# Layernorm, then 16-head attention and sign-weight projection summed with the input

A Trainium2 kernel in Tile, and a series of changes to it. Each change is traced through the code, then its result is given.

The kernel normalises x, projects queries, keys and values with fp32 operands split into hi and lo F32R parts, and runs attention over 16 batches, four groups of four heads each. Keys for all groups stay in `KB`, one 64-row half per parity with 48 data rows, 16 rows of ones and a zeroed opposite half. Queries rotate through three `QBS` tiles whose rows 48 and 49 of each half carry the negated row maximum. `m_unit` computes scores and takes row maxima ahead of time, `s_unit` recomputes the scores and exponentiates them on ScalarE, and `av_unit` accumulates values and the softmax sum into `avp`. An agenda of steps interleaves layernorm, projections, the feed-forward product and normalisation with this loop; `InOrder` keeps each engine in program order, and Tile places semaphores and slots.

## The reference

~~~python
import numpy as np
import jax
import jax.numpy as jnp
def _softmax(x, axis=-1):
    return jax.nn.softmax(x, axis=axis)
def _gelu(x):
    return jax.nn.gelu(x, approximate=True)
def _silu(x):
    return jax.nn.silu(x)
def _sigmoid(x):
    return jax.nn.sigmoid(x)
def _layernorm(x, axis=-1, eps=1e-05):
    m = jnp.mean(x, axis=axis, keepdims=True)
    v = jnp.var(x, axis=axis, keepdims=True)
    return (x - m) / jnp.sqrt(v + eps)
def _scatter_add(tgt, idx, src, axis=0):
    return tgt.at[idx].add(src)
def _segment_sum(src, seg, n):
    return jax.ops.segment_sum(src, seg, n)
kernel_name = 'mk_prb_d1_jaxref_r4_e641d0'
def setup_inputs(seed: int=0):
    np.random.seed(seed)
    _w = jnp.asarray
    def _L0_attn_setup():
        import jax, jax.numpy as jnp
        import numpy as np
        B, S, H, NH = (1, 1024, 256, 16)
        DH = H // NH
        def _split_heads(x):
            b, s, h = x.shape
            return jnp.transpose(x.reshape(b, s, NH, DH), (0, 2, 1, 3))
        key = jax.random.key(seed)
        ks = jax.random.split(key, 9)
        sc = 0.02
        return {'queries': jax.random.normal(ks[0], (B, S, H), jnp.float32), 'keys': jax.random.normal(ks[1], (B, S, H), jnp.float32), 'values': jax.random.normal(ks[2], (B, S, H), jnp.float32), 'Wq_w': jax.random.normal(ks[3], (H, H), jnp.float32) * sc, 'Wq_b': jax.random.normal(ks[4], (H,), jnp.float32) * sc, 'Wk_w': jax.random.normal(ks[5], (H, H), jnp.float32) * sc, 'Wk_b': jax.random.normal(ks[6], (H,), jnp.float32) * sc, 'Wv_w': jax.random.normal(ks[7], (H, H), jnp.float32) * sc, 'Wv_b': jax.random.normal(ks[8], (H,), jnp.float32) * sc}
    _L0_attn_in = _L0_attn_setup()
    def _L0_ffn_setup():
        import jax, jax.numpy as jnp
        import numpy as np
        MAX_VAL = 100.0
        key = jax.random.key(seed)
        k1, k2, k3 = jax.random.split(key, 3)
        B, S, D_IN, D_OUT = (4, 2048, 256, 256)
        x = jax.random.normal(k1, (B, S, D_IN), dtype=jnp.float32)
        weights = jax.random.normal(k2, (D_OUT, D_IN), dtype=jnp.float32)
        scale = jnp.ones((D_OUT,), dtype=jnp.float32)
        bias = jax.random.normal(k3, (D_OUT,), dtype=jnp.float32)
        return {'x': x, 'weights': weights, 'scale': scale, 'bias': bias}
    _L0_ffn_in = _L0_ffn_setup()
    _d = {'L0_attn_queries': _L0_attn_in['queries'], 'L0_attn_keys': _L0_attn_in['keys'], 'L0_attn_values': _L0_attn_in['values'], 'L0_attn_Wq_w': _L0_attn_in['Wq_w'], 'L0_attn_Wq_b': _L0_attn_in['Wq_b'], 'L0_attn_Wk_w': _L0_attn_in['Wk_w'], 'L0_attn_Wk_b': _L0_attn_in['Wk_b'], 'L0_attn_Wv_w': _L0_attn_in['Wv_w'], 'L0_attn_Wv_b': _L0_attn_in['Wv_b'], 'L0_ffn_weights': _L0_ffn_in['weights'], 'L0_ffn_scale': _L0_ffn_in['scale'], 'L0_ffn_bias': _L0_ffn_in['bias']}
    _x0 = _d['L0_attn_queries']
    _d['L0_attn_queries'] = jax.random.normal(jax.random.fold_in(jax.random.key(seed), 1), (16, 1024, 256), dtype=_x0.dtype)
    del _x0
    return _d
def reference(L0_attn_queries, L0_attn_keys, L0_attn_values, L0_attn_Wq_w, L0_attn_Wq_b, L0_attn_Wk_w, L0_attn_Wk_b, L0_attn_Wv_w, L0_attn_Wv_b, L0_ffn_weights, L0_ffn_scale, L0_ffn_bias):
    def _L0_attn_ref(queries, keys, values, Wq_w, Wq_b, Wk_w, Wk_b, Wv_w, Wv_b):
        import jax, jax.numpy as jnp
        import numpy as np
        B, S, H, NH = (1, 1024, 256, 16)
        DH = H // NH
        def _split_heads(x):
            b, s, h = x.shape
            return jnp.transpose(x.reshape(b, s, NH, DH), (0, 2, 1, 3))
        q = jax.nn.relu(queries @ Wq_w.T + Wq_b)
        k = jax.nn.relu(keys @ Wk_w.T + Wk_b)
        v = jax.nn.relu(values @ Wv_w.T + Wv_b)
        qh, kh, vh = (_split_heads(q), _split_heads(k), _split_heads(v))
        score = jnp.einsum('bhsd,bhtd->bhst', qh, kh) / jnp.sqrt(jnp.float32(DH))
        attn = jax.nn.softmax(score, axis=-1)
        a = jnp.einsum('bhst,bhtd->bhsd', attn, vh)
        a = jnp.transpose(a, (0, 1, 3, 2)).reshape(q.shape[0], q.shape[1], q.shape[2])
        return a + queries
    def _L0_ffn_ref(x, weights, scale, bias):
        import jax, jax.numpy as jnp
        import numpy as np
        MAX_VAL = 100.0
        w = (weights >= 0.0).astype(x.dtype) * 2.0 - 1.0
        y = jnp.einsum('bsi,oi->bso', x, w)
        y = y * scale + bias
        y = jnp.clip(y, -MAX_VAL, MAX_VAL)
        return y
    x = L0_attn_queries
    xn = _layernorm(x, axis=-1)
    x = x + _L0_attn_ref(xn, L0_attn_keys, L0_attn_values, L0_attn_Wq_w, L0_attn_Wq_b, L0_attn_Wk_w, L0_attn_Wk_b, L0_attn_Wv_w, L0_attn_Wv_b) + _L0_ffn_ref(xn, L0_ffn_weights, L0_ffn_scale, L0_ffn_bias)
    return x
_drawn_inputs = setup_inputs
def setup_inputs(seed=0):
    import zlib
    import numpy as np
    out = dict(_drawn_inputs(seed))
    spreads = {'L0_ffn_scale': (1.0, 0.2)}
    factors = {'L0_attn_keys': 8.0,
     'L0_attn_values': 8.0,
     'L0_attn_Wq_w': 8.0,
     'L0_attn_Wq_b': 8.0,
     'L0_attn_Wk_w': 8.0,
     'L0_attn_Wk_b': 55.889,
     'L0_attn_Wv_w': 8.0,
     'L0_attn_Wv_b': 64.0}
    for name, (base, spread) in spreads.items():
        noise = np.random.default_rng([zlib.crc32(name.encode()), seed]).standard_normal(out[name].shape)
        drawn = base * np.exp(spread * noise) if base else spread * noise
        out[name] = jnp.asarray(drawn.astype(out[name].dtype))
    for name, factor in factors.items():
        out[name] = (out[name] * factor).astype(out[name].dtype)
    return out
~~~

## The kernel

This version passes the check below.

~~~python
from contextlib import ExitStack
import concourse.bass as bass
import concourse.tile as tile
from concourse import mybir
from concourse.masks import make_identity
from concourse._compat import with_exitstack
F32 = mybir.dt.float32
F32R = mybir.dt.float32r
AF = mybir.ActivationFunctionType
ALU = mybir.AluOpType
AX = mybir.AxisListType
PSUM = bass.MemoryType.PSUM
DRAM = bass.MemoryType.DRAM
P = 128
LEAD = 10
EXTRA = 4
PATTERN = "DSMSMSSADCSMSMSSA"
RAMP = "DSMSMSSADCSMSMSSMA"
AV_LAG = 1
class InOrder:
    def __init__(self, tc, engine):
        self._tc, self._engine = tc, engine
    def __getattr__(self, name):
        method = getattr(self._engine, name)
        def call(*args, **kwargs):
            return self._tc.keep_in_program_order(method(*args, **kwargs))
        return call
@with_exitstack
def kernel_body(
    ctx: ExitStack,
    tc: tile.TileContext,
    x_in: bass.AP,
    keysT: bass.AP,
    valuesT: bass.AP,
    wqT: bass.AP,
    bq: bass.AP,
    wkT: bass.AP,
    bk: bass.AP,
    wvT: bass.AP,
    bv: bass.AP,
    wfT: bass.AP,
    fscale: bass.AP,
    fbias: bass.AP,
    out: bass.AP,
    NB: int,
):
    nc = tc.nc
    S = 1024
    H = 256
    NH = 16
    DH = 16
    HALF = 512
    NTT = S // P
    NG = NH // 4
    NHG = NB * NG * 2
    NSTEP = NHG * NTT
    RMAX = 3 * DH
    RALL = RMAX + 2
    cp = ctx.enter_context(tc.tile_pool(name="cp", bufs=1))
    ld = ctx.enter_context(tc.tile_pool(name="ld", bufs=2))
    wk = ctx.enter_context(tc.tile_pool(name="wk", bufs=2))
    pr_ = ctx.enter_context(tc.tile_pool(name="probs", bufs=10))
    dr = ctx.enter_context(tc.tile_pool(name="dr", bufs=2, space=DRAM))
    ps = ctx.enter_context(tc.tile_pool(name="ps", bufs=3, space=PSUM))
    psm = ctx.enter_context(tc.tile_pool(name="psm", bufs=2, space=PSUM))
    psa = ctx.enter_context(tc.tile_pool(name="psa", bufs=1, space=PSUM))
    pe = InOrder(tc, nc.tensor)
    ve = InOrder(tc, nc.vector)
    ac = InOrder(tc, nc.scalar)
    sy = InOrder(tc, nc.sync)
    po = InOrder(tc, nc.gpsimd)
    ident = cp.tile([P, P], F32, name="ident")
    make_identity(nc, ident)
    pick_z = cp.tile([P, 4 * DH], F32, name="pick_z")
    pick_n = cp.tile([P, 4 * DH], F32, name="pick_n")
    def make_picks():
        cols = ident.rearrange("k (j r) -> k j r", r=32)
        for t, src in (
            (pick_z, cols[:, :, DH : DH + 1].to_broadcast([P, 4, DH])),
            (pick_n, cols[:, :, 0:DH]),
        ):
            po.tensor_copy(t.rearrange("k (j d) -> k j d", d=DH), src)
    nhalf = cp.tile([P, 4], F32, name="nhalf")
    po.memset(nhalf, -0.5)
    def column(src, name):
        t = cp.tile([P, 2], F32, name=name)
        sy.dma_start(t, src.rearrange("(m p) -> p m", p=P))
        return t
    def load_x(b, e, queue):
        t = ld.tile([P, 4, H], F32, name="xres", bufs=4)
        queue.dma_start(
            t, x_in[b, e * HALF : (e + 1) * HALF, :].rearrange("(p jj) c -> p jj c", jj=4)
        )
        return t
    def fetch_w(src, raw):
        sy.dma_start(raw, src.rearrange("(k p) o -> p k o", p=P))
    def fetch_T(src, e, raw):
        sy.dma_start(
            raw, src.rearrange("(k p) s -> p k s", p=P)[:, :, e * HALF : (e + 1) * HALF]
        )
    def split(raw, hi, lo, hi_eng, lo_eng):
        for k in range(2):
            (hi_eng.copy if hi_eng is ac else hi_eng.tensor_copy)(hi[k], raw[:, k])
            lo_eng.tensor_tensor(lo[k], raw[:, k], hi[k].bitcast(F32), ALU.subtract)
        return hi, lo
    def halves(t):
        return [t[:, 0], t[:, 1]]
    def spare():
        t = pr_.tile([P, HALF], F32R, name="pt")
        return t
    PRODS = ((0, 0), (0, 1), (1, 0))
    def proj_T(w, xT, bias, m, dst, engs):
        acc = ps.tile([P, HALF], F32, name="ps")
        n = 0
        for a, c in PRODS:
            for k in range(2):
                pe.matmul(
                    acc,
                    w[a][k][:, m * P : (m + 1) * P],
                    xT[c][k],
                    start=(n == 0),
                    stop=(n == 5),
                )
                n += 1
        hi_eng, lo_eng = engs
        q32 = wk.tile([P, HALF], F32, name="q32")
        ac.activation(q32, acc, AF.Relu, bias=bias[:, m : m + 1])
        if hi_eng is ac:
            ac.activation(dst[:, 0], acc, AF.Relu, bias=bias[:, m : m + 1])
        elif hi_eng is ve:
            ve.tensor_scalar(dst[:, 0], acc, bias[:, m : m + 1], 0.0, ALU.add, ALU.max)
        else:
            hi_eng.tensor_copy(dst[:, 0], q32)
        lo_eng.tensor_tensor(dst[:, 1], q32, dst[:, 0].bitcast(F32), ALU.subtract)
    SEG_Q = (0, 1, 0)
    SEG_K = (0, 0, 1)
    KB = cp.tile([P, 2, 2, 2, 2, 2, HALF], F32R, name="KB")
    V = cp.tile([P, NTT, NH, DH + 1], F32, name="V")
    avp = psa.tile([P, HALF], F32, name="avp")
    QBS = [cp.tile([P, 2, 2, HALF], F32R, name=f"QB{i}") for i in range(3)]
    k_hl = dr.tile([2, 2, H, HALF], F32, name="k_hl", bufs=1)
    x_tiles = {}
    def k_proj(e, m, engs=(po, po), stored=(0, 1)):
        kk = wk.tile([P, 2, HALF], F32R, name="qsp", bufs=3)
        proj_T(WkT, kT[e], bkc, m, kk, engs)
        for h in stored:
            hl_store(k_hl[:, e], kk, m, h)
        return kk
    def hl_store(dst, src, m, h):
        r0 = m * P + h * 64
        sy.dma_start(
            dst[:, r0 : r0 + 64].rearrange("l p s -> p l s"),
            src[h * 64 : (h + 1) * 64].bitcast(F32),
        )
    def expand(dst, src, g, halves_, seg_of):
        for par in range(2):
            r0 = g * 64 + par * 32
            for seg in range(3):
                r = par * 64 + seg * DH
                sy.dma_start(
                    dst(r, par).bitcast(F32),
                    src[seg_of[seg], halves_, r0 : r0 + 32].rearrange(
                        "e (d pr) s -> d e (pr s)", pr=2
                    ),
                )
    def kb_load(g, e0=0, e1=2):
        def dst(r, par):
            return KB[r : r + DH, par, g // 2, e0:e1, g % 2].rearrange(
                "d e pr s -> d e (pr s)"
            )
        expand(dst, k_hl, g, slice(e0, e1), SEG_K)
    def zero_rows(g):
        for e in range(2):
            for par in range(2):
                po.memset(
                    KB[64 - par * 64 : 128 - par * 64, par, g // 2, e, g % 2].bitcast(F32), 0.0
                )
    def sel_tile(seg_of):
        t = pr_.tile([P, 2, 2, P], F32R, name="pt")
        ve.memset(t.bitcast(F32), 0.0)
        cols = ident[:, 0:64].rearrange("k (par d pr) -> k par d pr", par=2, pr=2)
        for pr in range(2):
            for seg in range(3):
                ve.tensor_copy(
                    t[:, pr, seg_of[seg]].rearrange("k (par r) -> k par r", par=2)[
                        :, :, seg * DH : (seg + 1) * DH
                    ],
                    cols[:, :, :, pr],
                )
        return t
    def spread(sel, pr, hl):
        acc = ps.tile([P, HALF], F32, name="ps")
        for part in range(2):
            pe.matmul(acc, sel[:, pr, part], hl[:, part], start=(part == 0), stop=(part == 1))
        return acc
    def k_spread(e, kk):
        for pr in range(2):
            acc = spread(sel_k, pr, kk)
            ac.copy(KB[0:RMAX, 0, 0, e, 0, pr], acc[0:RMAX])
            ve.tensor_copy(KB[64 : 64 + RMAX, 1, 0, e, 0, pr], acc[64 : 64 + RMAX])
    def q_spread(qsp):
        QB[0, 0] = QBS[0]
        for pr in range(2):
            acc = spread(sel_q, pr, qsp)
            if pr == 0:
                ac.copy(QBS[0][:, 0, pr], acc)
            else:
                ve.tensor_copy(QBS[0][:, 0, pr], acc)
    def pad_tile(value):
        t = pr_.tile([DH, HALF], F32, name="pt")
        po.memset(t, value)
        return t
    def pad_keys(ones):
        for par in range(2):
            sy.dma_start(
                KB[par * 64 + RMAX : (par + 1) * 64, par]
                .rearrange("r m e g pr s -> r (m e g pr) s")
                .bitcast(F32),
                ones.unsqueeze(1).to_broadcast([DH, 16, HALF]),
            )
    def pad_queries(i, zeros=None):
        if zeros is None:
            zeros = wk.tile([DH, HALF], F32, name="avs")
            po.memset(zeros, 0.0)
        for par in range(2):
            sy.dma_start(
                QBS[i][par * 64 + RMAX : (par + 1) * 64]
                .rearrange("r e pr s -> r (e pr) s")
                .bitcast(F32),
                zeros.unsqueeze(1).to_broadcast([DH, 4, HALF]),
            )
    def ln_stats(b, e, jj):
        bx = boxes.setdefault((b, e), {})
        if jj == 0:
            bx["st"] = wk.tile([P, 4, 6], F32, name="bnst")
        ve.bn_stats(bx["st"][:, jj], x_tiles[b, e][:, jj])
    def ln_scale(b, e):
        bx = boxes[b, e]
        mv = wk.tile([P, 4, 2], F32, name="bnmv")
        for jj in range(4):
            ve.bn_aggr(mv[:, jj], bx["st"][:, jj])
        vpe = wk.tile([P, 4], F32, name="vpe")
        po.tensor_scalar(vpe, mv[:, :, 1], 1e-5, None, ALU.add)
        rs = wk.tile([P, 4], F32, name="rs")
        po.tensor_tensor(rs, vpe, nhalf, ALU.pow)
        bx["ln"] = mv, rs
    def ln_apply(b, e, jj, eng):
        mv, rs = boxes[b, e]["ln"]
        eng.tensor_scalar(
            boxes[b, e]["xn"][:, jj],
            x_tiles[b, e][:, jj],
            mv[:, jj, 0:1],
            rs[:, jj : jj + 1],
            ALU.subtract,
            ALU.mult,
        )
    def transposed(xn, xT, k, hi_eng, lo_eng):
        tp = ps.tile([P, HALF], F32, name="ps")
        for jj in range(4):
            pe.transpose(tp[:, jj * P : (jj + 1) * P], xn[:, jj, k * P : (k + 1) * P], ident)
        src = tp
        if lo_eng is po:
            src = wk.tile([P, HALF], F32, name="q32")
            ac.copy(src, tp)
        if hi_eng is ac:
            ac.copy(xT[:, 0, k], tp)
        else:
            hi_eng.tensor_copy(xT[:, 0, k], src)
        lo_eng.tensor_tensor(xT[:, 1, k], src, xT[:, 0, k].bitcast(F32), ALU.subtract)
    def ffn(xT, y, hb):
        acc = ps.tile([P, 2, H], F32, name="ps")
        for j2 in range(2):
            jj = hb * 2 + j2
            n = 0
            for c in range(2):
                for k in range(2):
                    pe.matmul(
                        acc[:, j2],
                        xT[:, c, k, jj * P : (jj + 1) * P],
                        WfT[:, k],
                        start=(n == 0),
                        stop=(n == 3),
                    )
                    n += 1
        ve.tensor_tensor(
            y[:, hb * 2 : hb * 2 + 2],
            acc,
            fsc.unsqueeze(1).to_broadcast([P, 2, H]),
            ALU.mult,
        )
    def residual(b, e, xn, y):
        xt = x_tiles[b, e]
        po.tensor_tensor(y, y, fbi.unsqueeze(1).to_broadcast([P, 4, H]), ALU.add)
        po.tensor_scalar(y, y, -100.0, 100.0, ALU.max, ALU.min)
        po.tensor_tensor(xt, xt, xn, ALU.add)
        po.tensor_tensor(xt, xt, y, ALU.add)
    q_hl = {}
    QB = {}
    def qb_load(b, g, e0=0, e1=2):
        QB[b, g] = QBS[(b * NG + g) % 3]
        def dst(r, par):
            return QB[b, g][r : r + DH, e0:e1].rearrange("d e pr s -> d e (pr s)")
        expand(dst, q_hl[b], g, slice(e0, e1), SEG_Q)
    agenda = {}
    def at(step, fn, *args):
        agenda.setdefault(step, []).append((fn, args))
    def run_due(step):
        for k in sorted(agenda):
            if k <= step:
                for fn, args in agenda.pop(k):
                    fn(*args)
    boxes = {}
    def st_stats(b, e):
        for jj in range(4):
            ln_stats(b, e, jj)
        ln_scale(b, e)
    def st_apply(b, e, eng=po):
        bx = boxes[b, e]
        bx["xn"] = wk.tile([P, 4, H], F32, name="xn")
        bx["xT"] = wk.tile([P, 2, 2, HALF], F32R, name="xT")
        for jj in range(4):
            ln_apply(b, e, jj, eng)
    def st_trans(b, e, k, engs=(po, po)):
        transposed(boxes[b, e]["xn"], boxes[b, e]["xT"], k, *engs)
    def st_proj(b, e, m, engs=(po, po), stored=(0, 1)):
        xT = boxes[b, e]["xT"]
        qsp = wk.tile([P, 2, HALF], F32R, name="qsp", bufs=3)
        parts = [[xT[:, c, k] for k in range(2)] for c in range(2)]
        proj_T(WqT, parts, bqc, m, qsp, engs)
        if b not in q_hl:
            q_hl[b] = dr.tile([2, 2, H, HALF], F32, name="q_hl")
        for h in stored:
            hl_store(q_hl[b][:, e], qsp, m, h)
        boxes[b, e]["qsp", m] = qsp
        return qsp
    def st_store(b, e, m):
        sy.dma_start(
            q_hl[b][:, e, m * P : (m + 1) * P].rearrange("l p s -> p l s"),
            boxes[b, e].pop(("qsp", m)).bitcast(F32),
        )
    def st_ffn(b, e, hb):
        bx = boxes[b, e]
        if hb == 0:
            bx["y"] = wk.tile([P, 4, H], F32, name="y", bufs=1)
        ffn(bx["xT"], bx["y"], hb)
    def st_res(b, e):
        residual(b, e, boxes[b, e]["xn"], boxes[b, e]["y"])
    v32s = {}
    def vprep(e, hb):
        vt = vT[e]
        acc = ps.tile([P, 2, H], F32, name="ps")
        for j2 in range(2):
            tt = hb * 2 + j2
            n = 0
            for c, a in PRODS:
                for k in range(2):
                    pe.matmul(
                        acc[:, j2],
                        vt[c][k][:, tt * P : (tt + 1) * P],
                        WvT[a][k],
                        start=(n == 0),
                        stop=(n == 5),
                    )
                    n += 1
        v32 = wk.tile([P, 2, H], F32, name="q32")
        ac.copy(v32, acc)
        po.tensor_tensor(v32, v32, bvr.unsqueeze(1).to_broadcast([P, 2, H]), ALU.add)
        t0 = e * 4 + hb * 2
        v32s[t0] = v32
    def vrelu(e, hb):
        t0 = e * 4 + hb * 2
        ac.activation(
            V[:, t0 : t0 + 2, :, 0:DH],
            v32s.pop(t0).rearrange("p t (h d) -> p t h d", d=DH),
            AF.Relu,
        )
    def m_unit(nm, part):
        hg, t = divmod(nm, NTT)
        bg, e = divmod(hg, 2)
        b, g = divmod(bg, NG)
        pr, jj = divmod(t, 4)
        if t == 0 and part == 0:
            mts[hg] = wk.tile([P, 2, 2, 4, 2], F32, name="mt")
        t_q = QB[b, g]
        mp = psm.tile([P, 2, HALF], F32, name="mp")
        for par in range(2):
            rows = slice(0, P) if bg == 0 else slice(par * 64, par * 64 + RMAX)
            pe.matmul(
                mp[:, par],
                t_q[rows, e, pr, jj * P : (jj + 1) * P],
                KB[rows, par, g // 2, part, g % 2, pr],
                start=True,
                stop=True,
            )
        ve.tensor_reduce(mts[hg][:, :, pr, jj, part], mp, AX.X, ALU.max)
    mts = {}
    def row_max(hg):
        mt = mts.pop(hg)
        m1 = wk.tile([P, 16], F32, name="m1")
        ve.tensor_reduce(m1, mt.rearrange("p a c j t -> p (a c j) t"), AX.X, ALU.max)
        return m1
    def c_path(hg, m1):
        bg, e = divmod(hg, 2)
        b, g = divmod(bg, NG)
        tp = ps.tile([16, P], F32, name="ps")
        pe.transpose(tp, m1, ident)
        ch = wk.tile([16, 2, P], F32R, name="ch")
        ac.mul(ch[:, 0], tp, -1.0)
        ve.scalar_tensor_tensor(
            ch[:, 1], tp, -1.0, ch[:, 0].bitcast(F32), ALU.mult, ALU.subtract
        )
        for par in range(2):
            for part in range(2):
                row = par * 64 + RMAX + part
                sy.dma_start(
                    QB[b, g][row : row + 1, e]
                    .rearrange("o pr (jj p) -> o (pr jj) p", p=P)
                    .bitcast(F32),
                    ch[par * 8 : (par + 1) * 8, part].bitcast(F32),
                )
    probs = {}
    def s_unit(n, j):
        hg, t = divmod(n, NTT)
        bg, e = divmod(hg, 2)
        b, g = divmod(bg, NG)
        pr, par = divmod(j, 2)
        sp = ps.tile([P, HALF], F32, name="ps")
        pe.matmul(
                sp,
                KB[:, par, g // 2, t // 4, g % 2, pr, (t % 4) * P : (t % 4 + 1) * P],
                QB[b, g][:, e, pr],
                start=True,
                stop=True,
            )
        pt = pr_.tile([P, HALF], F32, name="pt")
        ac.activation(pt, sp, AF.Exp, scale=0.25)
        probs[n, j] = pt
    def av_unit(n):
        hg, t = divmod(n, NTT)
        g = (hg // 2) % NG
        for j in reversed(range(4)):
            pe.matmul(
                    avp[j * 32 : j * 32 + DH + 1],
                    V[:, t, g * 4 + j, :],
                    probs.pop((n, j)),
                    start=(t == 0),
                    stop=(t == NTT - 1),
                    tile_position=(0, j * 32),
                )
    avs = {}
    numer = {}
    rzb = {}
    def av_evac(hg):
        bg, e = divmod(hg, 2)
        if e == 0:
            avs[bg] = wk.tile([P, S], F32, name="avs")
        ac.copy(
            avs[bg][:, e * HALF : (e + 1) * HALF].rearrange("q (p jj) -> q jj p", jj=4),
            avp.rearrange("q (jj p) -> q jj p", jj=4),
        )
    def norm_gather(bg):
        b, g = divmod(bg, NG)
        m, gp = divmod(g, 2)
        a = avs.pop(bg)
        if gp == 0:
            numer[b, m] = wk.tile([P, S], F32, name="numer", bufs=1)
            rzb[b, m] = wk.tile([P, S], F32, name="rzb", bufs=1)
        nt = numer[b, m]
        z = wk.tile([P, 32], F32, name="z")
        for j in range(4):
            sy.dma_start(
                z[j * 32 : (j + 1) * 32],
                a[j * 32 + DH : j * 32 + DH + 1].rearrange("o (q s) -> o q s", s=32),
            )
        for j in range(4):
            r = gp * 64 + j * DH
            sy.dma_start(nt[r : r + DH], a[j * 32 : j * 32 + DH])
        zs[bg] = z
    def norm_recip(bg):
        rz = wk.tile([P, 32], F32, name="rz")
        ve.reciprocal(rz, zs.pop(bg))
        rd = dr.tile([4, S], F32, name="rd")
        sy.dma_start(rd.rearrange("j (q s) -> (j q) s", s=32), rz)
        rds[bg] = rd
    def norm_bcast(bg):
        b, g = divmod(bg, NG)
        m, gp = divmod(g, 2)
        zt, rd = rzb[b, m], rds.pop(bg)
        for j in range(4):
            r = gp * 64 + j * DH
            sy.dma_start(zt[r : r + DH], rd[j : j + 1].to_broadcast([DH, S]))
    def norm_finish(b, m, r0, r1):
        nt, zt, xt = numer[b, m], rzb[b, m], x_tiles[b, m].rearrange("p jj c -> p (jj c)")
        rows = slice(r0, r1)
        po.tensor_tensor(nt[rows], nt[rows], zt[rows], ALU.mult)
        po.tensor_tensor(nt[rows], nt[rows], xt[rows], ALU.add)
        sy.dma_start(out_rows(b, m)[rows], nt[rows])
    def out_rows(b, m):
        return out[b, m * HALF : (m + 1) * HALF, :].rearrange("(p jj) c -> p (jj c)", jj=4)
    def normalize(n, bg):
        b, g = divmod(bg, NG)
        at(n + 1, norm_gather, bg)
        at(n + 4, norm_recip, bg)
        at(n + 6, norm_bcast, bg)
        if bg == NB * NG - 2:
            at(n + 9, norm_finish, b, g // 2, 0, 64)
        elif g % 2 == 1:
            at(n + 9, norm_finish, b, g // 2, 0, P)
    def last_half(bg, e):
        b, g = divmod(bg, NG)
        m = g // 2
        nt, zt, xt = numer[b, m], rzb[b, m], x_tiles[b, m].rearrange("p jj c -> p (jj c)")
        zp = ps.tile([P, HALF], F32, name="ps")
        np_ = ps.tile([P, HALF], F32, name="ps")
        a = avs[bg][:, e * HALF : (e + 1) * HALF]
        pe.matmul(zp[64:P], pick_z, a, start=True, stop=True)
        pe.matmul(np_[64:P], pick_n, a, start=True, stop=True)
        for c0, eng in ((0, po), (H, ve)):
            cols = slice(e * HALF + c0, e * HALF + c0 + H)
            y, z, x = nt[64:P, cols], zt[64:P, cols], xt[64:P, cols]
            ve.reciprocal(z, zp[64:P, c0 : c0 + H])
            ve.tensor_tensor(y, np_[64:P, c0 : c0 + H], z, ALU.mult)
            eng.tensor_tensor(y, y, x, ALU.add)
            sy.dma_start(out_rows(b, m)[64:P, cols], y)
    zs, rds = {}, {}
    ve.memset(avp, 1.0)
    def pair(name, bufs=2, dtype=F32):
        t = wk.tile([P, 2, HALF], dtype, name=name, bufs=bufs)
        return t
    k_raw = []
    for e in range(2):
        raw = ld.tile([P, 2, HALF], F32, name="xres", bufs=4)
        k_raw.append(raw)
    x_tiles[0, 0] = load_x(0, 0, sy)
    wk_raw = wk.tile([P, 2, H], F32, name="q32")
    wq_raw = wk.tile([P, 2, H], F32, name="q32")
    fetch_w(wkT, wk_raw)
    fetch_T(keysT, 0, k_raw[0])
    bkc = column(bk, "bkc")
    fetch_w(wqT, wq_raw)
    bqc = column(bq, "bqc")
    fetch_T(keysT, 1, k_raw[1])
    v_raw = [pair("numer", 1), pair("rzb", 1)]
    fetch_T(valuesT, 0, v_raw[0])
    wv_raw = wk.tile([P, 2, H], F32, name="avs")
    fetch_w(wvT, wv_raw)
    x_tiles[0, 1] = load_x(0, 1, sy)
    wk_parts = wk.tile([P, 2, 2, H], F32R, name="y", bufs=1)
    wv_parts = wk.tile([P, 2, 2, H], F32R, name="avs")
    wq_parts = cp.tile([P, 2, 2, H], F32R, name="WqT")
    bvr = cp.tile([P, H], F32, name="bvr")
    def parts_of(t):
        return halves(t[:, 0]), halves(t[:, 1])
    sel_k = sel_tile((0, 0, 1))
    sel_q = sel_tile((0, 1, 0))
    ones, zeros = pad_tile(1.0), pad_tile(0.0)
    zero_rows(0)
    vT = []
    def v_split(e, hi_eng, lo_eng):
        vT.append(
            split(v_raw[e], [spare(), spare()], [spare(), spare()], hi_eng, lo_eng)
        )
    st_stats(0, 0)
    WkT = split(wk_raw, *parts_of(wk_parts), ac, ve)
    kT = [split(k_raw[0], *parts_of(QBS[2]), ac, ve)]
    st_apply(0, 0, ve)
    WqT = split(wq_raw, *parts_of(wq_parts), ac, po)
    kk0 = k_proj(0, 0, (ac, ve), ())
    st_trans(0, 0, 0, (ac, ve))
    st_trans(0, 0, 1, (ac, ve))
    k_spread(0, kk0)
    pad_keys(ones)
    pad_queries(0, zeros)
    sy.dma_start(bvr, bv.unsqueeze(0).to_broadcast([P, H]))
    fetch_T(valuesT, 1, v_raw[1])
    kT.append(split(k_raw[1], *parts_of(QBS[1]), po, po))
    st_stats(0, 1)
    st_apply(0, 1)
    qsp0 = st_proj(0, 0, 0, (ac, ve), ())
    kk1 = k_proj(1, 0, (ac, ve), ())
    q_spread(qsp0)
    k_spread(1, kk1)
    hl_store(k_hl[:, 0], kk0, 0, 1)
    hl_store(k_hl[:, 1], kk1, 0, 1)
    hl_store(q_hl[0][:, 0], qsp0, 0, 1)
    WvT = [halves(wv_parts[:, 0]), halves(wv_parts[:, 1])]
    po.memset(V[:, :, :, DH : DH + 1], 1.0)
    fsc = cp.tile([P, H], F32, name="fsc")
    fbi = cp.tile([P, H], F32, name="fbi")
    WfT = cp.tile([P, 2, H], F32R, name="WfT")
    wf = []
    def ffn_loads():
        raw = wk.tile([P, 2, H], F32, name="avs")
        fetch_w(wfT, raw)
        wf.append(raw)
        for t, src in ((fsc, fscale), (fbi, fbias)):
            sy.dma_start(t, src.unsqueeze(0).to_broadcast([P, H]))
    def ffn_signs():
        w = wf[0]
        po.tensor_scalar(w, w, 0.0, 2.0, ALU.is_ge, ALU.mult)
        po.tensor_scalar(WfT, w, -1.0, None, ALU.add)
    L0 = -LEAD
    at(L0, kb_load, 1)
    at(L0 + 2, st_trans, 0, 1, 0, (ac, po))
    at(L0 + 2, st_trans, 0, 1, 1, (ac, po))
    at(L0 + 4, st_proj, 0, 1, 0, (ac, po))
    at(L0 + 4, qb_load, 0, 0, 1, 2)
    at(L0 + 4, split, wv_raw, *parts_of(wv_parts), ac, po)
    at(L0 + 4, v_split, 0, ac, po)
    at(L0 + 5, v_split, 1, ac, po)
    at(L0 + 7, ffn_loads)
    at(L0 + 7, vprep, 0, 0)
    at(L0 + 8, vprep, 0, 1)
    at(L0 + 8, vrelu, 0, 0)
    at(L0 + 9, vprep, 1, 0)
    at(L0 + 9, vrelu, 0, 1)
    at(0, vprep, 1, 1)
    at(0, vrelu, 1, 0)
    at(0, k_proj, 1, 1, (ac, po))
    at(1, vrelu, 1, 1)
    at(1, zero_rows, 1)
    at(1, pad_queries, 1)
    at(6, pad_queries, 2)
    at(3, k_proj, 0, 1)
    at(4, kb_load, 2)
    at(5, kb_load, 3)
    at(6, st_proj, 0, 0, 1)
    at(8, st_proj, 0, 1, 1)
    at(-1, ffn_signs)
    at(10, st_ffn, 0, 0, 0)
    at(12, st_ffn, 0, 0, 1)
    at(13, st_res, 0, 0)
    at(4, zero_rows, 2)
    at(16, st_ffn, 0, 1, 0)
    at(18, st_ffn, 0, 1, 1)
    at(19, st_res, 0, 1)
    at(7, zero_rows, 3)
    at(60, make_picks)
    def fetch_x(b, e):
        x_tiles[b, e] = load_x(b, e, sy)
    def begin_batch(b):
        n0 = (b - 1) * 64
        for e in range(2):
            n = n0 + (11 if b == 1 else 4) + 18 * e
            at(n - 2, fetch_x, b, e)
            for jj in range(4):
                at(n + 2 + jj, ln_stats, b, e, jj)
            at(n + 6, ln_scale, b, e)
            at(n + 6, st_apply, b, e)
            at(n + 11, st_trans, b, e, 0)
            at(n + 12, st_trans, b, e, 1)
            for m in range(2):
                at(n + 16 + 2 * m, st_proj, b, e, m, (po, po), ())
                at(n + 18 + 2 * m, st_store, b, e, m)
            at(n + 19, st_ffn, b, e, 0)
            at(n + 21, st_ffn, b, e, 1)
            at(n + 22, st_res, b, e)
    pend = {}
    def m_next(k, part):
        if k >= NSTEP:
            return
        m_unit(k, part)
        if part == 1:
            if k % NTT == NTT - 1:
                pend[k // NTT] = row_max(k // NTT)
            nxt = k // 16 + 1
            if k % 16 == 11 and nxt < NB * NG:
                qb_load(nxt // NG, nxt % NG)
    def c_next():
        for hg in list(pend):
            c_path(hg, pend.pop(hg))
    def a_next(n):
        if not 0 <= n < NSTEP:
            return
        av_unit(n)
        if n % NTT == NTT - 1:
            hg = n // NTT
            av_evac(hg)
            if hg >= NHG - 2:
                at(n + 1, last_half, hg // 2, hg % 2)
            elif hg % 2 == 1:
                normalize(n, hg // 2)
    units = iter([(k, part) for k in range(NSTEP) for part in range(2)])
    def m_token():
        unit = next(units, None)
        if unit:
            m_next(*unit)
    for k in range(LEAD):
        run_due(k - LEAD)
        m_token()
        c_next()
        m_token()
    for n0 in range(0, NSTEP + AV_LAG, 2):
        if n0 < NSTEP - 64 and n0 % 64 == 0:
            begin_batch(n0 // 64 + 1)
        ss = [(n0 + i // 4, 3 - i % 4) for i in range(8)]
        aa = [n0 - AV_LAG, n0 + 1 - AV_LAG]
        dd = [n0, n0 + 1]
        for c in RAMP if n0 < 2 * EXTRA else PATTERN:
            if c == "S":
                n, j = ss.pop(0)
                if n < NSTEP:
                    s_unit(n, j)
            elif c == "M":
                m_token()
            elif c == "A":
                a_next(aa.pop(0))
            elif c == "C":
                c_next()
            elif c == "D":
                run_due(dd.pop(0))
    run_due(NSTEP + 100)
    assert not agenda
_INS = [
    "L0_attn_queries",
    "L0_attn_keys",
    "L0_attn_values",
    "L0_attn_Wq_w",
    "L0_attn_Wq_b",
    "L0_attn_Wk_w",
    "L0_attn_Wk_b",
    "L0_attn_Wv_w",
    "L0_attn_Wv_b",
    "L0_ffn_weights",
    "L0_ffn_scale",
    "L0_ffn_bias",
]
_TRANSPOSED = {
    "L0_attn_keys",
    "L0_attn_values",
    "L0_attn_Wq_w",
    "L0_attn_Wk_w",
    "L0_attn_Wv_w",
    "L0_ffn_weights",
}
_PERMUTED = {
    "L0_attn_Wq_w": (4, 1, 2, 2, 16),
    "L0_attn_Wq_b": (4, 1, 2, 2, 16),
    "L0_attn_Wk_w": (4, 1, 2, 2, 16),
    "L0_attn_Wk_b": (4, 1, 2, 2, 16),
}
def build(nc, arrays, nb):
    args = []
    for name, a in arrays.items():
        args.append(
            nc.dram_tensor(name, a.shape, mybir.dt.from_np(a.dtype), kind="ExternalInput").ap()
        )
    args.append(
        nc.dram_tensor("out_0_dram", (nb, 1024, 256), F32, kind="ExternalOutput").ap()
    )
    with tile.TileContext(nc) as tc:
        kernel_body(tc, *args, nb)
def kernel(**inputs):
    import numpy as np
    import concourse.bacc as bacc
    from concourse.bass_utils import run_bass_kernel_spmd
    nc = bacc.Bacc("TRN2", target_bir_lowering=False, num_devices=1)
    arrays = {}
    for name in _INS:
        a = np.asarray(inputs[name])
        if name in _TRANSPOSED:
            a = a.reshape(a.shape[-2:]).T
        if name in _PERMUTED:
            r = a.reshape(a.shape[:-1] + _PERMUTED[name])
            r = np.moveaxis(r, (-2, -1, -4, -3), (-4, -3, -2, -1))
            a = r.reshape(a.shape)
        arrays[f"in_{name}_dram"] = np.ascontiguousarray(a)
    build(nc, arrays, arrays["in_L0_attn_queries_dram"].shape[0])
    r = run_bass_kernel_spmd(nc, [arrays], core_ids=[0])
    return r.results[0]["out_0_dram"]
~~~

## The check

Each version is built for the chip and then run in the instruction-level simulator with its race detector on. The run must end, and the outputs must be finite and agree with the reference within bounds. A version can fail by a data race (a PSUM bank conflict among them), a semaphore race, a deadlock, NaN or inf, wrong values, a read of memory that it has not written, or a refusal by the build. The simulator fills memory that was never written with NaN and refuses most reads of bytes that still belong to an earlier tile. Tile gives a tile its slot at its first write; tiles of one tag take their slots in the order in which the code first writes them, while other ready work may be reordered; a deadlock over slots is found when the kernel is built.

## Change 1, to the kernel above

~~~diff
--- before.py
+++ after.py
@@ -218,10 +218,7 @@
                 .bitcast(F32),
                 ones.unsqueeze(1).to_broadcast([DH, 16, HALF]),
             )
-    def pad_queries(i, zeros=None):
-        if zeros is None:
-            zeros = wk.tile([DH, HALF], F32, name="avs")
-            po.memset(zeros, 0.0)
+    def pad_queries(i, zeros):
         for par in range(2):
             sy.dma_start(
                 QBS[i][par * 64 + RMAX : (par + 1) * 64]
@@ -244,16 +241,14 @@
         rs = wk.tile([P, 4], F32, name="rs")
         po.tensor_tensor(rs, vpe, nhalf, ALU.pow)
         bx["ln"] = mv, rs
-    def ln_apply(b, e, jj, eng):
-        mv, rs = boxes[b, e]["ln"]
-        eng.tensor_scalar(
-            boxes[b, e]["xn"][:, jj],
-            x_tiles[b, e][:, jj],
-            mv[:, jj, 0:1],
-            rs[:, jj : jj + 1],
-            ALU.subtract,
-            ALU.mult,
-        )
+    def ln_apply(b, e, mv, rs, eng):
+        xt = x_tiles[b, e]
+        xn = wk.tile([P, 4, H], F32, name="xn")
+        for jj in range(4):
+            eng.tensor_scalar(
+                xn[:, jj], xt[:, jj], mv[:, jj, 0:1], rs[:, jj : jj + 1], ALU.subtract, ALU.mult
+            )
+        return xn
     def transposed(xn, xT, k, hi_eng, lo_eng):
         tp = ps.tile([P, HALF], F32, name="ps")
         for jj in range(4):
@@ -316,10 +311,8 @@
         ln_scale(b, e)
     def st_apply(b, e, eng=po):
         bx = boxes[b, e]
-        bx["xn"] = wk.tile([P, 4, H], F32, name="xn")
+        bx["xn"] = ln_apply(b, e, *bx["ln"], eng)
         bx["xT"] = wk.tile([P, 2, 2, HALF], F32R, name="xT")
-        for jj in range(4):
-            ln_apply(b, e, jj, eng)
     def st_trans(b, e, k, engs=(po, po)):
         transposed(boxes[b, e]["xn"], boxes[b, e]["xT"], k, *engs)
     def st_proj(b, e, m, engs=(po, po), stored=(0, 1)):
@@ -384,14 +377,14 @@
         t_q = QB[b, g]
         mp = psm.tile([P, 2, HALF], F32, name="mp")
         for par in range(2):
-            rows = slice(0, P) if bg == 0 else slice(par * 64, par * 64 + RMAX)
+            r0 = par * 64
             pe.matmul(
-                mp[:, par],
-                t_q[rows, e, pr, jj * P : (jj + 1) * P],
-                KB[rows, par, g // 2, part, g % 2, pr],
-                start=True,
-                stop=True,
-            )
+                    mp[:, par],
+                    t_q[r0 : r0 + RMAX, e, pr, jj * P : (jj + 1) * P],
+                    KB[r0 : r0 + RMAX, par, g // 2, part, g % 2, pr],
+                    start=True,
+                    stop=True,
+                )
         ve.tensor_reduce(mts[hg][:, :, pr, jj, part], mp, AX.X, ALU.max)
     mts = {}
     def row_max(hg):
@@ -554,7 +547,6 @@
     sel_k = sel_tile((0, 0, 1))
     sel_q = sel_tile((0, 1, 0))
     ones, zeros = pad_tile(1.0), pad_tile(0.0)
-    zero_rows(0)
     vT = []
     def v_split(e, hi_eng, lo_eng):
         vT.append(
@@ -564,18 +556,14 @@
     WkT = split(wk_raw, *parts_of(wk_parts), ac, ve)
     kT = [split(k_raw[0], *parts_of(QBS[2]), ac, ve)]
     st_apply(0, 0, ve)
-    WqT = split(wq_raw, *parts_of(wq_parts), ac, po)
+    WqT = split(wq_raw, *parts_of(wq_parts), ac, ve)
     kk0 = k_proj(0, 0, (ac, ve), ())
     st_trans(0, 0, 0, (ac, ve))
     st_trans(0, 0, 1, (ac, ve))
     k_spread(0, kk0)
-    pad_keys(ones)
-    pad_queries(0, zeros)
     sy.dma_start(bvr, bv.unsqueeze(0).to_broadcast([P, H]))
     fetch_T(valuesT, 1, v_raw[1])
-    kT.append(split(k_raw[1], *parts_of(QBS[1]), po, po))
-    st_stats(0, 1)
-    st_apply(0, 1)
+    kT.append(split(k_raw[1], *parts_of(QBS[1]), ac, ve))
     qsp0 = st_proj(0, 0, 0, (ac, ve), ())
     kk1 = k_proj(1, 0, (ac, ve), ())
     q_spread(qsp0)
@@ -583,7 +571,10 @@
     hl_store(k_hl[:, 0], kk0, 0, 1)
     hl_store(k_hl[:, 1], kk1, 0, 1)
     hl_store(q_hl[0][:, 0], qsp0, 0, 1)
-    WvT = [halves(wv_parts[:, 0]), halves(wv_parts[:, 1])]
+    WvT = split(wv_raw, *parts_of(wv_parts), po, po)
+    st_stats(0, 1)
+    st_apply(0, 1, po)
+    v_split(0, ac, po)
     po.memset(V[:, :, :, DH : DH + 1], 1.0)
     fsc = cp.tile([P, H], F32, name="fsc")
     fbi = cp.tile([P, H], F32, name="fbi")
@@ -603,24 +594,22 @@
     at(L0, kb_load, 1)
     at(L0 + 2, st_trans, 0, 1, 0, (ac, po))
     at(L0 + 2, st_trans, 0, 1, 1, (ac, po))
+    at(L0 + 3, pad_keys, ones)
+    at(L0 + 3, pad_queries, 0, zeros)
     at(L0 + 4, st_proj, 0, 1, 0, (ac, po))
     at(L0 + 4, qb_load, 0, 0, 1, 2)
-    at(L0 + 4, split, wv_raw, *parts_of(wv_parts), ac, po)
-    at(L0 + 4, v_split, 0, ac, po)
+    at(L0 + 4, zero_rows, 0)
     at(L0 + 5, v_split, 1, ac, po)
-    at(L0 + 7, ffn_loads)
-    at(L0 + 7, vprep, 0, 0)
-    at(L0 + 8, vprep, 0, 1)
-    at(L0 + 8, vrelu, 0, 0)
-    at(L0 + 9, vprep, 1, 0)
-    at(L0 + 9, vrelu, 0, 1)
-    at(0, vprep, 1, 1)
-    at(0, vrelu, 1, 0)
-    at(0, k_proj, 1, 1, (ac, po))
-    at(1, vrelu, 1, 1)
-    at(1, zero_rows, 1)
-    at(1, pad_queries, 1)
-    at(6, pad_queries, 2)
+    at(L0 + 6, ffn_loads)
+    at(L0 + 6, zero_rows, 1)
+    at(0, vrelu, 0, 0)
+    at(1, vrelu, 0, 1)
+    at(1, vprep, 1, 0)
+    at(1, vprep, 1, 1)
+    at(2, vrelu, 1, 0)
+    at(3, vrelu, 1, 1)
+    at(0, pad_queries, 1, zeros)
+    at(6, pad_queries, 2, zeros)
     at(3, k_proj, 0, 1)
     at(4, kb_load, 2)
     at(5, kb_load, 3)
@@ -630,11 +619,11 @@
     at(10, st_ffn, 0, 0, 0)
     at(12, st_ffn, 0, 0, 1)
     at(13, st_res, 0, 0)
-    at(4, zero_rows, 2)
+    at(-2, zero_rows, 2)
     at(16, st_ffn, 0, 1, 0)
     at(18, st_ffn, 0, 1, 1)
     at(19, st_res, 0, 1)
-    at(7, zero_rows, 3)
+    at(2, zero_rows, 3)
     at(60, make_picks)
     def fetch_x(b, e):
         x_tiles[b, e] = load_x(b, e, sy)
@@ -690,6 +679,9 @@
         m_token()
         c_next()
         m_token()
+    vprep(0, 0)
+    vprep(0, 1)
+    k_proj(1, 1, (ac, po))
     for n0 in range(0, NSTEP + AV_LAG, 2):
         if n0 < NSTEP - 64 and n0 % 64 == 0:
             begin_batch(n0 // 64 + 1)
~~~

The change narrows `m_unit` to `RMAX` rows, shares one `zeros` tile among the `pad_queries` calls, and reorders setup, calling `vprep` and `k_proj(1, 1)` after the lead loop. Two things are to be checked: whether `zeros` can keep its `pt` slot until its last `pad_queries` without blocking later `pt` tiles, and whether `k_proj` can get a `q32` slot given where `vrelu` stands on `ac`.

Tag `pt` has 10 slots. By `at(L0 + 5, v_split, 1, ac, po)` the last reads of `sel_k`, `sel_q` and `ones` have been issued, so `zeros` and eight spares make 9. `vprep(0, 1)` ends the use of four spares before `s_unit` starts, and `vprep(1, 1)` at step 1 the other four. After that two steps of probabilities, 8 tiles, plus `zeros` make 9 until step 6. That place holds.

Tag `q32` has 2 slots. After the lead loop `vprep(0, 0)` and `vprep(0, 1)` each take one with `ac.copy(v32, acc)`, to be read last by `vrelu(0, 0)` at step 0 and `vrelu(0, 1)` at step 1. `k_proj(1, 1, (ac, po))` comes between, and its `ac.activation(q32, ...)` needs a third slot with none free.

`vrelu(0, 0)`, which would release one, is also on `ac`, and `InOrder` holds it behind that activation. Each waits for the other. The exponentials queue there too, so `ps` fills its 3 slots with the projection's `acc` and two `sp` tiles, and the third `sp` stops `pe`.

Verdict: it deadlocks.

Result: the version deadlocked.

~~~text
DeadlockException: Deadlock detected!
Tile q32_503 (needed by I-504, InstActivation from kernel.py::26) is waiting for a slot of tag 'q32' (without tag= or offset=, a tile's tag is its name) of pool 'wk' (bufs=2); all of that tag's slots are held by q32_476, q32_492.
Tile ps_528 (needed by I-529, InstMatmult from kernel.py::26) is waiting for a slot of tag 'ps' (without tag= or offset=, a tile's tag is its name) of pool 'ps' (bufs=3); all of that tag's slots are held by ps_496, ps_512, ps_520.
If the tiles on a line above must be live at the same time, raise bufs= for their tag or give some of them another tag.
  line 760, in kernel: build(nc, arrays, arrays["in_L0_attn_queries_dram"].shape[0])
  line 743, in build: with tile.TileContext(nc) as tc:
~~~

## Change 2, to the kernel above

~~~diff
--- before.py
+++ after.py
@@ -244,16 +244,14 @@
         rs = wk.tile([P, 4], F32, name="rs")
         po.tensor_tensor(rs, vpe, nhalf, ALU.pow)
         bx["ln"] = mv, rs
-    def ln_apply(b, e, jj, eng):
-        mv, rs = boxes[b, e]["ln"]
-        eng.tensor_scalar(
-            boxes[b, e]["xn"][:, jj],
-            x_tiles[b, e][:, jj],
-            mv[:, jj, 0:1],
-            rs[:, jj : jj + 1],
-            ALU.subtract,
-            ALU.mult,
-        )
+    def ln_apply(b, e, mv, rs, eng):
+        xt = x_tiles[b, e]
+        xn = wk.tile([P, 4, H], F32, name="xn")
+        for jj in range(4):
+            eng.tensor_scalar(
+                xn[:, jj], xt[:, jj], mv[:, jj, 0:1], rs[:, jj : jj + 1], ALU.subtract, ALU.mult
+            )
+        return xn
     def transposed(xn, xT, k, hi_eng, lo_eng):
         tp = ps.tile([P, HALF], F32, name="ps")
         for jj in range(4):
@@ -316,10 +314,8 @@
         ln_scale(b, e)
     def st_apply(b, e, eng=po):
         bx = boxes[b, e]
-        bx["xn"] = wk.tile([P, 4, H], F32, name="xn")
+        bx["xn"] = ln_apply(b, e, *bx["ln"], eng)
         bx["xT"] = wk.tile([P, 2, 2, HALF], F32R, name="xT")
-        for jj in range(4):
-            ln_apply(b, e, jj, eng)
     def st_trans(b, e, k, engs=(po, po)):
         transposed(boxes[b, e]["xn"], boxes[b, e]["xT"], k, *engs)
     def st_proj(b, e, m, engs=(po, po), stored=(0, 1)):
@@ -384,14 +380,14 @@
         t_q = QB[b, g]
         mp = psm.tile([P, 2, HALF], F32, name="mp")
         for par in range(2):
-            rows = slice(0, P) if bg == 0 else slice(par * 64, par * 64 + RMAX)
+            r0 = par * 64
             pe.matmul(
-                mp[:, par],
-                t_q[rows, e, pr, jj * P : (jj + 1) * P],
-                KB[rows, par, g // 2, part, g % 2, pr],
-                start=True,
-                stop=True,
-            )
+                    mp[:, par],
+                    t_q[r0 : r0 + RMAX, e, pr, jj * P : (jj + 1) * P],
+                    KB[r0 : r0 + RMAX, par, g // 2, part, g % 2, pr],
+                    start=True,
+                    stop=True,
+                )
         ve.tensor_reduce(mts[hg][:, :, pr, jj, part], mp, AX.X, ALU.max)
     mts = {}
     def row_max(hg):
@@ -554,7 +550,6 @@
     sel_k = sel_tile((0, 0, 1))
     sel_q = sel_tile((0, 1, 0))
     ones, zeros = pad_tile(1.0), pad_tile(0.0)
-    zero_rows(0)
     vT = []
     def v_split(e, hi_eng, lo_eng):
         vT.append(
@@ -564,18 +559,14 @@
     WkT = split(wk_raw, *parts_of(wk_parts), ac, ve)
     kT = [split(k_raw[0], *parts_of(QBS[2]), ac, ve)]
     st_apply(0, 0, ve)
-    WqT = split(wq_raw, *parts_of(wq_parts), ac, po)
+    WqT = split(wq_raw, *parts_of(wq_parts), ac, ve)
     kk0 = k_proj(0, 0, (ac, ve), ())
     st_trans(0, 0, 0, (ac, ve))
     st_trans(0, 0, 1, (ac, ve))
     k_spread(0, kk0)
-    pad_keys(ones)
-    pad_queries(0, zeros)
     sy.dma_start(bvr, bv.unsqueeze(0).to_broadcast([P, H]))
     fetch_T(valuesT, 1, v_raw[1])
-    kT.append(split(k_raw[1], *parts_of(QBS[1]), po, po))
-    st_stats(0, 1)
-    st_apply(0, 1)
+    kT.append(split(k_raw[1], *parts_of(QBS[1]), ac, ve))
     qsp0 = st_proj(0, 0, 0, (ac, ve), ())
     kk1 = k_proj(1, 0, (ac, ve), ())
     q_spread(qsp0)
@@ -583,7 +574,10 @@
     hl_store(k_hl[:, 0], kk0, 0, 1)
     hl_store(k_hl[:, 1], kk1, 0, 1)
     hl_store(q_hl[0][:, 0], qsp0, 0, 1)
-    WvT = [halves(wv_parts[:, 0]), halves(wv_parts[:, 1])]
+    WvT = split(wv_raw, *parts_of(wv_parts), po, po)
+    st_stats(0, 1)
+    st_apply(0, 1, po)
+    v_split(0, ac, po)
     po.memset(V[:, :, :, DH : DH + 1], 1.0)
     fsc = cp.tile([P, H], F32, name="fsc")
     fbi = cp.tile([P, H], F32, name="fbi")
@@ -603,22 +597,20 @@
     at(L0, kb_load, 1)
     at(L0 + 2, st_trans, 0, 1, 0, (ac, po))
     at(L0 + 2, st_trans, 0, 1, 1, (ac, po))
+    at(L0 + 3, pad_keys, ones)
+    at(L0 + 3, pad_queries, 0, zeros)
     at(L0 + 4, st_proj, 0, 1, 0, (ac, po))
     at(L0 + 4, qb_load, 0, 0, 1, 2)
-    at(L0 + 4, split, wv_raw, *parts_of(wv_parts), ac, po)
-    at(L0 + 4, v_split, 0, ac, po)
+    at(L0 + 4, zero_rows, 0)
     at(L0 + 5, v_split, 1, ac, po)
-    at(L0 + 7, ffn_loads)
-    at(L0 + 7, vprep, 0, 0)
-    at(L0 + 8, vprep, 0, 1)
-    at(L0 + 8, vrelu, 0, 0)
-    at(L0 + 9, vprep, 1, 0)
-    at(L0 + 9, vrelu, 0, 1)
-    at(0, vprep, 1, 1)
-    at(0, vrelu, 1, 0)
-    at(0, k_proj, 1, 1, (ac, po))
-    at(1, vrelu, 1, 1)
-    at(1, zero_rows, 1)
+    at(L0 + 6, ffn_loads)
+    at(L0 + 6, zero_rows, 1)
+    at(0, vrelu, 0, 0)
+    at(1, vrelu, 0, 1)
+    at(1, vprep, 1, 0)
+    at(1, vprep, 1, 1)
+    at(2, vrelu, 1, 0)
+    at(3, vrelu, 1, 1)
     at(1, pad_queries, 1)
     at(6, pad_queries, 2)
     at(3, k_proj, 0, 1)
@@ -630,11 +622,11 @@
     at(10, st_ffn, 0, 0, 0)
     at(12, st_ffn, 0, 0, 1)
     at(13, st_res, 0, 0)
-    at(4, zero_rows, 2)
+    at(-2, zero_rows, 2)
     at(16, st_ffn, 0, 1, 0)
     at(18, st_ffn, 0, 1, 1)
     at(19, st_res, 0, 1)
-    at(7, zero_rows, 3)
+    at(2, zero_rows, 3)
     at(60, make_picks)
     def fetch_x(b, e):
         x_tiles[b, e] = load_x(b, e, sy)
@@ -690,6 +682,9 @@
         m_token()
         c_next()
         m_token()
+    vprep(0, 0)
+    vprep(0, 1)
+    k_proj(1, 1, (ac, po))
     for n0 in range(0, NSTEP + AV_LAG, 2):
         if n0 < NSTEP - 64 and n0 % 64 == 0:
             begin_batch(n0 // 64 + 1)
~~~

The change narrows `m_unit` to `RMAX` rows, lets `ln_apply` create `xn`, and reorders padding, zeroing and value setup, with two `vprep` calls and `k_proj(1, 1)` after the lead loop. Two things are to be checked: whether `zero_rows`, `pad_keys` and `pad_queries` write their rows before `s_unit` reads them, and whether each `q32` tile's slot is released ahead of the `ac` write that needs it.

The lead loop runs steps -10 to -1. `pad_keys(ones)` and `pad_queries(0, zeros)` are due at -7, and `zero_rows` for groups 0, 1, 2 and 3 at -6, -4, -2 and 2. `pad_queries` for `QBS[1]` and `QBS[2]` is due at 1 and 6. `s_unit` reaches groups 0 to 3 at n = 0, 16, 32 and 48, so each row is written by an earlier call, and Tile orders the reads behind the writes.

`q32` has `bufs=2`. Below the lead loop, `vprep(0, 0)` and `vprep(0, 1)` fill both slots through `ac.copy(v32, acc)`. Their last readers are `vrelu(0, 0)` and `vrelu(0, 1)`, due at steps 0 and 1 of the main loop. `k_proj(1, 1, (ac, po))` is traced before that loop, and its first ScalarE instruction writes a third `q32` tile.

That write waits for `vrelu(0, 0)` to free a slot. `vrelu(0, 0)` is later on the same `ac`, kept in program order, so it waits for the write. The circle is closed. Behind it, `k_proj`'s `acc` and two unread `sp` tiles hold all 3 `ps` slots, and the third score matmul waits as well.

Verdict: it deadlocks.

Result: the version deadlocked.

~~~text
DeadlockException: Deadlock detected!
Tile q32_503 (needed by I-504, InstActivation from kernel.py::26) is waiting for a slot of tag 'q32' (without tag= or offset=, a tile's tag is its name) of pool 'wk' (bufs=2); all of that tag's slots are held by q32_476, q32_492.
Tile ps_526 (needed by I-527, InstMatmult from kernel.py::26) is waiting for a slot of tag 'ps' (without tag= or offset=, a tile's tag is its name) of pool 'ps' (bufs=3); all of that tag's slots are held by ps_496, ps_510, ps_518.
If the tiles on a line above must be live at the same time, raise bufs= for their tag or give some of them another tag.
  line 763, in kernel: build(nc, arrays, arrays["in_L0_attn_queries_dram"].shape[0])
  line 746, in build: with tile.TileContext(nc) as tc:
~~~

## Change 3, to the kernel above

~~~diff
--- before.py
+++ after.py
@@ -384,14 +384,14 @@
         t_q = QB[b, g]
         mp = psm.tile([P, 2, HALF], F32, name="mp")
         for par in range(2):
-            rows = slice(0, P) if bg == 0 else slice(par * 64, par * 64 + RMAX)
+            r0 = par * 64
             pe.matmul(
-                mp[:, par],
-                t_q[rows, e, pr, jj * P : (jj + 1) * P],
-                KB[rows, par, g // 2, part, g % 2, pr],
-                start=True,
-                stop=True,
-            )
+                    mp[:, par],
+                    t_q[r0 : r0 + RMAX, e, pr, jj * P : (jj + 1) * P],
+                    KB[r0 : r0 + RMAX, par, g // 2, part, g % 2, pr],
+                    start=True,
+                    stop=True,
+                )
         ve.tensor_reduce(mts[hg][:, :, pr, jj, part], mp, AX.X, ALU.max)
     mts = {}
     def row_max(hg):
~~~

The change makes `m_unit` contract only the `RMAX` rows of one parity for every group, where group 0 of the first batch used all 128 rows. Two things are to be checked: whether the rows left out added nothing to the scores for `bg == 0`, and whether the `RMAX` rows of `KB` and `QBS[0]` are fully written before the first `m_unit` reads them.

For `bg == 0` and `par` 0 the old slice added rows 48 to 127 to the 48 data rows. In rows 48 to 63 `KB` holds ones from `pad_keys`, and `QBS[0]` holds zeros: `q_spread` copies zero rows there for `e` 0, and `pad_queries(0, zeros)` supplies them for `e` 1. `c_path(0)` overwrites rows 48 and 49 for `e` 0 only, after `row_max(0)` has followed every `m_unit` of `hg` 0; `hg` 1 reads `e` 1. In rows 64 to 127 `KB` is zero from `zero_rows(0)` and the queries are finite. All 80 products are zero, and parity 1 mirrors this.

The rows kept, 0 to 47 and 64 to 111, are written by `k_spread(0, kk0)` and `k_spread(1, kk1)` for both `pr`, in the setup above the lead loop. `q_spread(qsp0)` writes `QBS[0]` for `e` 0. `qb_load(0, 0, 1, 2)`, due at `L0 + 4`, fills `e` 1, and `m_unit(8, 0)` first reads it at `L0 + 8`. Tile orders each read behind its write.

Verdict: it passes the check.

Result: the version passed the check.

## Change 4, on top of change 3

~~~diff
--- before.py
+++ after.py
@@ -244,16 +244,14 @@
         rs = wk.tile([P, 4], F32, name="rs")
         po.tensor_tensor(rs, vpe, nhalf, ALU.pow)
         bx["ln"] = mv, rs
-    def ln_apply(b, e, jj, eng):
-        mv, rs = boxes[b, e]["ln"]
-        eng.tensor_scalar(
-            boxes[b, e]["xn"][:, jj],
-            x_tiles[b, e][:, jj],
-            mv[:, jj, 0:1],
-            rs[:, jj : jj + 1],
-            ALU.subtract,
-            ALU.mult,
-        )
+    def ln_apply(b, e, mv, rs, eng):
+        xt = x_tiles[b, e]
+        xn = wk.tile([P, 4, H], F32, name="xn")
+        for jj in range(4):
+            eng.tensor_scalar(
+                xn[:, jj], xt[:, jj], mv[:, jj, 0:1], rs[:, jj : jj + 1], ALU.subtract, ALU.mult
+            )
+        return xn
     def transposed(xn, xT, k, hi_eng, lo_eng):
         tp = ps.tile([P, HALF], F32, name="ps")
         for jj in range(4):
@@ -316,10 +314,8 @@
         ln_scale(b, e)
     def st_apply(b, e, eng=po):
         bx = boxes[b, e]
-        bx["xn"] = wk.tile([P, 4, H], F32, name="xn")
+        bx["xn"] = ln_apply(b, e, *bx["ln"], eng)
         bx["xT"] = wk.tile([P, 2, 2, HALF], F32R, name="xT")
-        for jj in range(4):
-            ln_apply(b, e, jj, eng)
     def st_trans(b, e, k, engs=(po, po)):
         transposed(boxes[b, e]["xn"], boxes[b, e]["xT"], k, *engs)
     def st_proj(b, e, m, engs=(po, po), stored=(0, 1)):
@@ -554,7 +550,6 @@
     sel_k = sel_tile((0, 0, 1))
     sel_q = sel_tile((0, 1, 0))
     ones, zeros = pad_tile(1.0), pad_tile(0.0)
-    zero_rows(0)
     vT = []
     def v_split(e, hi_eng, lo_eng):
         vT.append(
@@ -564,18 +559,16 @@
     WkT = split(wk_raw, *parts_of(wk_parts), ac, ve)
     kT = [split(k_raw[0], *parts_of(QBS[2]), ac, ve)]
     st_apply(0, 0, ve)
-    WqT = split(wq_raw, *parts_of(wq_parts), ac, po)
+    WqT = split(wq_raw, *parts_of(wq_parts), ac, ve)
     kk0 = k_proj(0, 0, (ac, ve), ())
     st_trans(0, 0, 0, (ac, ve))
     st_trans(0, 0, 1, (ac, ve))
     k_spread(0, kk0)
-    pad_keys(ones)
-    pad_queries(0, zeros)
     sy.dma_start(bvr, bv.unsqueeze(0).to_broadcast([P, H]))
     fetch_T(valuesT, 1, v_raw[1])
-    kT.append(split(k_raw[1], *parts_of(QBS[1]), po, po))
+    kT.append(split(k_raw[1], *parts_of(QBS[1]), ac, ve))
     st_stats(0, 1)
-    st_apply(0, 1)
+    st_apply(0, 1, po)
     qsp0 = st_proj(0, 0, 0, (ac, ve), ())
     kk1 = k_proj(1, 0, (ac, ve), ())
     q_spread(qsp0)
@@ -583,7 +576,8 @@
     hl_store(k_hl[:, 0], kk0, 0, 1)
     hl_store(k_hl[:, 1], kk1, 0, 1)
     hl_store(q_hl[0][:, 0], qsp0, 0, 1)
-    WvT = [halves(wv_parts[:, 0]), halves(wv_parts[:, 1])]
+    WvT = split(wv_raw, *parts_of(wv_parts), ac, po)
+    v_split(0, ac, po)
     po.memset(V[:, :, :, DH : DH + 1], 1.0)
     fsc = cp.tile([P, H], F32, name="fsc")
     fbi = cp.tile([P, H], F32, name="fbi")
@@ -601,24 +595,20 @@
         po.tensor_scalar(WfT, w, -1.0, None, ALU.add)
     L0 = -LEAD
     at(L0, kb_load, 1)
-    at(L0 + 2, st_trans, 0, 1, 0, (ac, po))
-    at(L0 + 2, st_trans, 0, 1, 1, (ac, po))
-    at(L0 + 4, st_proj, 0, 1, 0, (ac, po))
-    at(L0 + 4, qb_load, 0, 0, 1, 2)
-    at(L0 + 4, split, wv_raw, *parts_of(wv_parts), ac, po)
-    at(L0 + 4, v_split, 0, ac, po)
+    at(L0 + 3, st_trans, 0, 1, 0, (ac, po))
+    at(L0 + 3, st_trans, 0, 1, 1, (ac, po))
+    at(L0 + 3, pad_keys, ones)
+    at(L0 + 3, pad_queries, 0, zeros)
+    at(L0 + 5, st_proj, 0, 1, 0, (ac, po))
+    at(L0 + 5, qb_load, 0, 0, 1, 2)
+    at(L0 + 5, zero_rows, 0)
     at(L0 + 5, v_split, 1, ac, po)
-    at(L0 + 7, ffn_loads)
-    at(L0 + 7, vprep, 0, 0)
-    at(L0 + 8, vprep, 0, 1)
-    at(L0 + 8, vrelu, 0, 0)
-    at(L0 + 9, vprep, 1, 0)
-    at(L0 + 9, vrelu, 0, 1)
-    at(0, vprep, 1, 1)
-    at(0, vrelu, 1, 0)
-    at(0, k_proj, 1, 1, (ac, po))
-    at(1, vrelu, 1, 1)
-    at(1, zero_rows, 1)
+    at(L0 + 6, ffn_loads)
+    at(L0 + 6, zero_rows, 1)
+    at(1, vprep, 1, 0)
+    at(1, vprep, 1, 1)
+    at(2, vrelu, 1, 0)
+    at(3, vrelu, 1, 1)
     at(1, pad_queries, 1)
     at(6, pad_queries, 2)
     at(3, k_proj, 0, 1)
@@ -630,7 +620,7 @@
     at(10, st_ffn, 0, 0, 0)
     at(12, st_ffn, 0, 0, 1)
     at(13, st_res, 0, 0)
-    at(4, zero_rows, 2)
+    at(-2, zero_rows, 2)
     at(16, st_ffn, 0, 1, 0)
     at(18, st_ffn, 0, 1, 1)
     at(19, st_res, 0, 1)
~~~

The change lets `ln_apply` create `xn`, moves the padding, zeroing and value splitting, and rewrites the agenda entries for `vprep`, `vrelu` and `k_proj`. Two things are to be checked: whether every token tile of `V` that `av_unit` reads is written beforehand, and whether both halves of `k_hl` for the second block of channels are stored before `kb_load` fetches groups 2 and 3.

`av_unit` reads `V[:, t, g * 4 + j, :]`, 17 columns. Column 16 comes from the memset of `V[:, :, :, DH : DH + 1]`; columns 0 to 15 come from `vrelu(e, hb)`, at `t0 = e * 4 + hb * 2`. The agenda holds `vrelu` for (1, 0) at step 2 and (1, 1) at step 3, so `t0` is 4 and 6. Token tiles 0 to 3 have one written column of 17 per head.

In the pass `n0 = 0`, `aa` is [-1, 0], so the second "A" calls `av_unit(0)`. Its first matmul takes `V[:, 0, 3, :]` with 16 unwritten columns, and the read of `V` is refused. On a chip leftover bytes would enter the sums.

The second place fails too. `kb_load` for groups 2 and 3 fetches both halves of channels 128 to 255, while `k_proj(0, 1)` at step 3 stores half 0. It is met later: those loads follow that call's stores on `sy`, and its matmuls follow `av_unit(0)` on `pe`, where the Trainium skill's page "TensorE: Matmul & The Clock Gate" has matmuls complete in program order.

Verdict: it reads memory that it has not written, or goes out of bounds.

Result: the version read memory that it had not written, or went out of bounds.

~~~text
RuntimeError: Attempt to read data for sbuf tensor V_88 (id: 11) accessed memory that's partially uninitialized
~~~
